# A change to a kernel

A Trainium2 kernel in raw Bass. Each change is traced through the code before it is run; then its result is given, and at the end why.

## The inputs

From the reference program:

~~~python
kernel_name = 'mk_conv_seq_d2_conv_nchw128_r2_345388'
~~~

The reference program's inputs, by name, type and shape:

~~~text
x: float32 [8, 64, 64, 64]
L0_conv_gn_g: float32 [64]
L0_conv_gn_b: float32 [64]
L0_conv_ciw: float32 [64, 64]
L0_conv_cib: float32 [64]
L0_conv_pe: float32 [1000, 64]
L0_conv_ln1g: float32 [64]
L0_conv_ln1b: float32 [64]
L0_conv_wq: float32 [64, 64]
L0_conv_bq: float32 [64]
L0_conv_wk: float32 [64, 64]
L0_conv_bk: float32 [64]
L0_conv_wv: float32 [64, 64]
L0_conv_bv: float32 [64]
L0_conv_win: float32 [192, 64]
L0_conv_bin_: float32 [192]
L0_conv_wout: float32 [64, 64]
L0_conv_bout: float32 [64]
L0_conv_ln2g: float32 [64]
L0_conv_ln2b: float32 [64]
L0_conv_w1: float32 [128, 64]
L0_conv_b1: float32 [128]
L0_conv_w2: float32 [128, 64]
L0_conv_b2: float32 [128]
L0_conv_w3: float32 [64, 128]
L0_conv_b3: float32 [64]
L0_conv_cow: float32 [64, 64]
L0_conv_cob: float32 [64]
L1_conv_w1: float32 [64, 64, 3, 3]
L1_conv_b1: float32 [64]
L1_conv_w2: float32 [64, 64, 3, 3]
L1_conv_b2: float32 [64]
~~~

## The kernel

This version passes the check below. Parts that the changes do not touch are left out, as marked.

~~~python
import concourse.bass as bass
from concourse import mybir
from contextlib import ExitStack
B, C, HW = 8, 64, 64
HEADS = 8
HD = C // HEADS
HID = 2 * C
PIX = HW * HW
TILE = 2 * HW
TILES = PIX // TILE
PAIRS = B // 2
P = 2 * C
SLOTS = HW // 2 + 1
# ... lines 14 to 20 left out
ALU, ACT, AX = mybir.AluOpType, mybir.ActivationFunctionType, mybir.AxisListType
K_ID, K_CEN, K_MEAN, K_GRP, K_END = 0, P, 2 * P, 3 * P, 4 * P
def wait(eng, sem, n):
    if isinstance(n, int) and n <= 0:
        return
    eng.wait_ge(sem, n)
def setup_weights(nc, d, top):
    with ExitStack() as ctx:
        def sb(name, shape, dt=F32):
            return ctx.enter_context(nc.sbuf_tensor(name, shape, dt))
        def ps(name, shape):
            return ctx.enter_context(nc.psum_tensor(name, shape, F32))
        def sem(name):
# ... lines 34 to 40 stand in the diff
        w2n = sb("w2n", [HID, 2, C])
        w3n = sb("w3n", [C, HID])
        binr = sb("binr", [1, 3 * C])
        ones1 = sb("ones1", [1, P])
        vec = sb("vec", [C, 12])
        pen = sb("pen", [B, C])
        pet = sb("pet", [C, B])
        cw = [sb(f"cw{k}", [C, C, TAPS * TAPS]) for k in range(2)]
        cw2 = sb("cw2", [C, TAPS * TAPS, 2, C])
# ... lines 50 to 59 stand in the diff
        outer = sb("outer", [P, 2, P])
        xst = top["xs"][:, :, :, :].rearrange("p b s w -> p (b s w)")
        st = sb("st", [P, 8, 6])
        mv = sb("mv", [P, PAIRS, 2])
# ... lines 64 to 84 stand in the diff
            rows, width = d[name].shape
            return d[name].unsqueeze(1).broadcast_to([rows, 2, width])
        def column(name):
            return d[name].rearrange("(n a) -> n a", a=1)
        core = [
            (win[:, :, :], d["L0_conv_win"].rearrange("(t o) i -> o t i", t=3)),
            (top["consts"][:, :], d["consts"][:, 0:K_GRP]), (group[:, :], d["consts"][:, K_GRP:K_END]),
            (wout2[:, :, :], twice("L0_conv_wout")), (cow2[:, :, :], twice("L0_conv_cow")),
# ... lines 93 to 99 stand in the diff
                  (BV, "L0_conv_bv"))]
# ... lines 101 to 108 stand in the diff
        taps = [(cw[k][:, :, :], d[f"L1_conv_w{k + 1}"].rearrange("o i a b -> o i (a b)")) for k in range(2)]
        all_core, all_rest = 16 * len(core), 16 * len(rest)
        at = {}
# ... lines 112 to 158 left out
        def _(dve):
            n = [0]
            def link(ins, name=None):
                n[0] += 1
                ins.then_inc(dve_done, 1)
                dve.wait_ge(dve_done, n[0])
                if name:
                    at[name] = n[0]
            def gn_chunks():
                n = yield
                done = 0
                for p in range(PAIRS):
                    dve.wait_ge(xin[p], 16)
                    for q in range(8):
# ... lines 173 to 175 left out
                        done += 1
# ... lines 177 to 195 stand in the diff
            link(dve.tensor_copy(wiT[:, :, :], pt[0][0:C, 0:3 * C].rearrange("p (t o) -> p t o", t=3)), "wiT")
            dve.wait_ge(pe_done, 2)
            for k in range(2):
                half = slice(C * k, C * k + C)
                link(dve.tensor_copy(top["woutT"][half, half], pt[1][half, 0:C]))
# ... lines 201 to 204 left out
            dve.wait_ge(pe_done, 3)
            link(dve.tensor_copy(w1raw[:, :], pt[2][:, 0:HID]))
            link(dve.tensor_copy(top["w2T"][:, :], pt[2][:, HID:2 * HID]), "w1raw")
            dve.wait_ge(pe_done, 4)
            link(dve.tensor_copy(rq[:, :], pt[3][0:C, 0:3 * C]))
# ... lines 210 to 273 stand in the diff
                act.dma_start(dst, src).then_inc(core_loaded, 16)
# ... lines 275 to 284 stand in the diff
                pool.dma_start(dst, src).then_inc(taps_loaded, 16)
            for dst, src in rest:
                pool.dma_start(dst, src).then_inc(rest_loaded, 16)
# ... lines 288 to 292 left out
        def _(pe):
            def need(name):
                pe.wait_ge(dve_done, at[name])
# ... lines 296 to 309 left out
            m.then_inc(pe_done, 1)
            need("rq")
            pe.matmul(pt[4][0:C, 0:3 * C], center[0:C, 0:C], rqg[:, :], start=True, stop=True).then_inc(pe_done, 1)
            pe.matmul(pt[5][:, 0:3 * C], reps[:, 0, :], rq[:, :], start=True, stop=False)
            for t in range(3):
# ... lines 315 to 321 stand in the diff
            need("w1raw")
            pe.matmul(pt[2][:, 0:1], cowrep[:, :, :].rearrange("p a b -> p (a b)"), vec[:, B3:B3 + 1],
                      start=True, stop=True)
            pe.matmul(pt[2][:, 8:9], w1raw[0:C, :], vec[:, LN2B:LN2B + 1], start=True, stop=True)\
                .then_inc(pe_done, 1)
            for k in range(2):
                pe.wait_ge(cw2_done, 2 * (k + 1))
                wait(pe, convf_out, BLOCKS * k)
                for ky in range(TAPS):
                    for kx in range(TAPS):
                        m = pe.transpose(pt[3 + ky][:, C * kx:C * (kx + 1)],
                                         cw2[:, TAPS * ky + kx, :, :].rearrange("p a b -> p (a b)"), ident[0:C, 0:C])
                m.then_inc(taps_mm, 1)
# ... lines 335 to 349 stand in the diff
            return ctx.enter_context(nc.sbuf_tensor(name, shape, dt))
        def ps(name, shape):
            return ctx.enter_context(nc.psum_tensor(name, shape, F32))
        def sem(name):
            return ctx.enter_context(nc.semaphore(name))
# ... lines 355 to 367 stand in the diff
# ... lines 368 to 377 left out
# ... lines 378 to 411 stand in the diff
                .broadcast_to([P, 2, B, HD, HEADS])
# ... lines 413 to 416 left out
        def p2_product(eng, k, b):
# ... lines 418 to 420 left out
            v = qkv[k][:, js, 2 * C:3 * C].rearrange("p j (h e) -> p j h e", h=HEADS).unsqueeze(2)\
                .broadcast_to([P, 2, B, HEADS, HD])
# ... lines 423 to 435 stand in the diff
            for blk in range(DUOS):
                wait(pe, p1_dve, DUOS * t + blk + 1)
# ... lines 438 to 448 left out
        def pe_av(pe, t):
            wait(pe, p2_dve, DUOS * (t + 1))
            wait(pe, gated_done, 2 * t - 1)
# ... lines 452 to 473 stand in the diff
        def pe_g(pe, t, k, e):
            if e == 1:
                wait(pe, shift_done, upto(t + 2))
            half = slice(C * e, C * e + C)
            pe.matmul((b6, b3)[e][:, :], top["w2T"][half, :], z1[k][half, :], start=True, stop=True).then_inc(g_mm, 1)
# ... lines 479 to 493 left out
        def pe_a(pe, t, e):
# ... lines 495 to 499 left out
            half = slice(C * e, C * e + C)
            pe.matmul((b4, b6)[e][:, :], top["w1T"][half, :], tn2[half, :], start=True, stop=True).then_inc(a_mm, 1)
# ... lines 502 to 511 stand in the diff
        def pe_out(pe, t, e):
            wait(pe, gated_done, 2 * t + e + 1)
# ... lines 514 to 547 stand in the diff
            act.activation(z[:, :], b4[:, :], ACT.Identity).then_inc(z_out, 1)
        def act_z1(act, t, k):
            wait(act, z1_mm, t + 1)
            act.activation(z1[k][:, :], b6[:, :], ACT.Identity, bias=cols[:, 1:2]).then_inc(z1_out, 1)
# ... lines 552 to 576 left out
        def dve_softmax_sum(dve, t):
# ... lines 578 to 583 left out
            dve.reciprocal(rden[:, :], den[:, :]).then_inc(rden_done, 1)
        def dve_attn(dve, t):
            wait(dve, rden_done, t + 1)
            wait(dve, p2_dve, DUOS * t)
# ... lines 588 to 621 stand in the diff
# ... lines 622 to 635 left out
        def dve_tn2(dve, t):
# ... lines 637 to 639 left out
            dve.tensor_tensor(tn2[:, :], b2[:, :], cen2[:, :], ALU.mult).then_inc(tn2_done, 1)
        def dve_gated(dve, t, e):
            wait(dve, a_mm, 2 * t + e + 1)
            wait(dve, gelu_out, 2 * t + e + 1)
# ... lines 644 to 733 stand in the diff
                dve_rrep(dve, t - 1)
            if cur:
                dve_p2(dve, t, k, range(1, DUOS))
            if old:
# ... lines 738 to 791 stand in the diff
        @block.tensor
        def _(pe):
# ... lines 794 to 800 stand in the diff
            dve.memset(xs[0:C, :, 0, 1:1 + HW], 0.0).then_inc(rows_zeroed, 1)
            dve.memset(xs[C:P, :, SLOTS - 1, 1:1 + HW], 0.0).then_inc(rows_zeroed, 1)
            dve.memset(xs[:, :, :, 0:PADW:PADW - 1], 0.0).then_inc(rows_zeroed, 1)
            run(dve, dve_iteration)
        @block.gpsimd
        def _(pool):
# ... lines 807 to 813 stand in the diff
        def sb(name, shape, dt=F32):
            return ctx.enter_context(nc.sbuf_tensor(name, shape, dt))
        def sem(name):
            return ctx.enter_context(nc.semaphore(name))
        QA = [(0, 7), (7, 7), (14, 7), (21, 6), (27, 6)]
        NA = len(QA)
        WIDE, CHUNK = 16, 8
        NW, NC = 2, 4
        PER_IMAGE = STEPS * NA
        RING, BANKS = 3, 4
        xs, cols = top["xs"], top["cols"]
# ... lines 825 to 937 left out
        def dve_x(dve, img, s, q):
            s0, cnt = QA[q]
            k = s * NA + q
            dve.wait_ge(flat_mm, img * PER_IMAGE + k + 1)
            parts = [(slice(0, P), s0, cnt)]
            if q == 0:
                parts = [(slice(C, P), 0, 1), (slice(0, P), 1, cnt - 1)]
            if q == NA - 1:
                parts = [(slice(0, C), SLOTS - 1, 1), (slice(0, P), s0, cnt - 1)]
            for part, p0, pc in parts:
                view = xs[part, bass.ds(img, 1), p0:p0 + pc, 1:1 + HW].rearrange("p b s w -> p (b s) w")
                m = dve.scalar_tensor_tensor(view, flat[k % BANKS][part, p0 - s0:p0 - s0 + pc, :], cols[part, 8:9], view,
                                             ALU.add, ALU.add)
            m.then_inc(x_added, 1)
# ... lines 952 to 1031 left out
def program(nc, d):
    with ExitStack() as ctx:
        def sb(name, shape, dt=F32):
            return ctx.enter_context(nc.sbuf_tensor(name, shape, dt))
        top = {
            "cols": sb("cols", [P, 9]),
            "cwh": [sb(f"cwh{k}", [P, 2, (PRODS, TAPS)[k], P], F32R) for k in range(2)],
# ... lines 1039 to 1057 stand in the diff
        conv_steps(nc, d, top)
# ... lines 1059 to 1061 left out
def kernel(**inputs):
# ... lines 1063 to 1068 left out
    for k in range(2):
        half = slice(C * k, C * k + C)
# ... lines 1071 to 1086 left out
~~~

## The check

Each version is built for the chip and then run in the instruction-level simulator with its race detector on. The run must end, and the outputs must be finite and agree with the reference within bounds. A version can fail by a data race, a semaphore race, a deadlock, NaN or inf, wrong values, a read of memory that it has not written, or a refusal by the build. The simulator fills memory that was never written with NaN and refuses most reads of bytes that still belong to an earlier tile. The race detector takes semaphore waits and drains, with what follows from them, as order. Queue order serves between TensorE's matmuls and transposes, except in the row-tile case below; on another engine it does not order a compute instruction's write after an earlier compute instruction's read, whatever the distance. It also counts as data races, when nothing orders them, two engines on one PSUM bank and 32-partition quadrant, reads included; two matmuls from different row tiles of one tiling mode into one bank and quadrant; and two Pool instructions in which different Q7 cores both read or both write the same 16 partitions, the cores being counted from each operand's start partition. A wait on an engine's compute instruction covers its earlier compute instructions. Most reads of SBUF or PSUM bytes last written under another tensor's name are refused, padding included.

## Change 1, to the kernel above

~~~diff
--- before.py
+++ after.py
@@ -34,7 +34,7 @@
             return ctx.enter_context(nc.semaphore(name))
         win = sb("win", [C, 3, C])
         wqkv = sb("wqkv", [C, 3, C])
-        ciw = sb("ciw", [C, C])
+        ciw2 = sb("ciw2", [C, 2, C])
         wout2 = sb("wout2", [C, 2, C])
         cow2 = sb("cow2", [C, 2, C])
         w1n = sb("w1n", [HID, 2, C])
@@ -50,10 +50,13 @@
         wiT = sb("wiT", [C, 3, C])
         rq = sb("rq", [C, 3 * C])
         rqg = sb("rqg", [C, 3 * C])
-        basis = sb("basis", [C, 4 * C])
+        basis = sb("basis", [C, 5 * C])
         reps = sb("reps", [C, 4, P])
         w1raw = sb("w1raw", [P, HID])
-        wall = sb("wall", [C, 4 * C])
+        wall = sb("wall", [P, 5 * C])
+        gcol = sb("gcol", [P, 2])
+        bvrow = sb("bvrow", [P, 2, C])
+        bvcol = sb("bvcol", [P, 1])
         cowrep = sb("cowrep", [C, 2, C])
         convf = sb("convf", [P, 2, TAPS, P])
         convu = sb("convu", [P, 2, PRODS, P])
@@ -64,21 +67,23 @@
         means = sb("means", [P, PAIRS])
         dev = sb("dev", [P, PAIRS])
         wvar = sb("wvar", [P, PAIRS])
-        mu = sb("mu", [C, B])
-        gvar = sb("gvar", [C, B])
-        gexp = sb("gexp", [C, B])
-        ga = sb("ga", [C, B])
-        gb = sb("gb", [C, B])
-        cvec = sb("cvec", [C, B])
-        beta = sb("beta", [B, 2, 4 * C], F32R)
+        mu = sb("mu", [P, PAIRS])
+        gvar = sb("gvar", [P, PAIRS])
+        gexp = sb("gexp", [P, PAIRS])
+        ga = sb("ga", [P, PAIRS])
+        gb = sb("gb", [P, PAIRS])
+        cvec = sb("cvec", [C, 2, B])
+        high = sb("high", [2 * B, 5 * C], F32R)
+        low = sb("low", [2 * B, 5 * C])
+        rows_of = sb("rows_of", [2 * B, 6])
         pt = [ps(f"pset{k}", [P, 512]) for k in range(8)]
         core_loaded, rest_loaded, pe_done, dve_done = sem("core_loaded"), sem("rest_loaded"), sem("pe_done"), sem("dve_done")
         taps_loaded, cw2_done, taps_mm, convf_zero = sem("taps_loaded"), sem("cw2_done"), sem("taps_mm"), sem("convf_zero")
         convf_out, outer_done, sides_done, scaled = sem("convf_out"), sem("outer_done"), sem("sides_done"), sem("scaled")
-        whi_done, wlo_done, wcat_act = sem("whi_done"), sem("wlo_done"), sem("wcat_act")
+        whi_done, wlo_done = sem("whi_done"), sem("wlo_done")
         xin = [sem(f"xin{p}") for p in range(PAIRS)]
-        rs_ready, beta_moved = sem("rs_ready"), sem("beta_moved")
-        GN_G, GN_B, LN1G, LN1B, BQ, BK, BV, CIB, B3, LN2B = range(10)
+        rs_ready = sem("rs_ready")
+        LN1G, LN1B, BQ, BK, BV, CIB, B3, LN2B = range(8)
         ident, center = top["consts"][:, K_ID:K_ID + P], top["consts"][:, K_CEN:K_CEN + P]
         group = sb("group", [P, P])
         def twice(name):
@@ -93,7 +98,7 @@
             (pen[:, :], d["L0_conv_pe"][0:B, :]),
             (wqkv[:, 0, :], d["L0_conv_wq"]), (wqkv[:, 1, :], d["L0_conv_wk"]), (wqkv[:, 2, :], d["L0_conv_wv"]),
             (w1n[:, :, :], twice("L0_conv_w1")), (w2n[:, :, :], twice("L0_conv_w2")),
-            (ciw[:, :], d["L0_conv_ciw"]), (binr[:, :], d["L0_conv_bin_"].rearrange("(a n) -> a n", a=1)),
+            (ciw2[:, :, :], twice("L0_conv_ciw")), (binr[:, :], d["L0_conv_bin_"].rearrange("(a n) -> a n", a=1)),
         ]
         core += [(vec[:, col:col + 1], column(name)) for col, name in
                  ((LN1G, "L0_conv_ln1g"), (LN1B, "L0_conv_ln1b"), (BQ, "L0_conv_bq"), (BK, "L0_conv_bk"),
@@ -101,8 +106,9 @@
         rest = [(top["cols"][C * k:C * k + C, 0:1], column("L0_conv_ln2g")) for k in range(2)]
         rest += [(w3n[:, :], d["L0_conv_w3"])]
         rest += [(vec[:, col:col + 1], column(name)) for col, name in
-                 ((B3, "L0_conv_b3"), (LN2B, "L0_conv_ln2b"), (GN_G, "L0_conv_gn_g"), (GN_B, "L0_conv_gn_b"),
-                  (CIB, "L0_conv_cib"))]
+                 ((B3, "L0_conv_b3"), (LN2B, "L0_conv_ln2b"), (CIB, "L0_conv_cib"))]
+        rest += [(gcol[C * k:C * k + C, col:col + 1], column(name)) for k in range(2)
+                 for col, name in ((0, "L0_conv_gn_g"), (1, "L0_conv_gn_b"))]
         rest += [(top["cols"][:, col:col + 1], column(name)) for col, name in ((2, "L0_conv_b1"), (3, "L0_conv_b2"))]
         rest += [(top["cols"][C * k:C * k + C, col:col + 1], column(name)) for k in range(2) for col, name in
                  ((1, "L0_conv_bout"), (4, "L0_conv_cob"), (6, "L1_conv_b1"), (7, "L1_conv_b2"))]
@@ -177,19 +183,23 @@
                         if done == n:
                             n, done = (yield), 0
                 yield
-            def low_weights(i):
-                dve.wait_ge(wcat_act, i + 1)
-                link(dve.scalar_tensor_tensor(top["wcat_lo"][0:C, i, :], wall[:, :], ga[:, i:i + 1],
-                                              top["wcat_hi"][0:C, i, :].bitcast(F32), ALU.mult, ALU.subtract))
             link(dve.memset(ones1[:, :], 1.0))
             link(dve.memset(gexp[:, :], -0.5))
             link(dve.memset(top["half"][:, :], -0.5))
-            link(dve.memset(top["xt_hi"][C:C + 1, :, :].bitcast(F32), 1.0))
-            link(dve.memset(top["xt_lo"][C:C + 1, :, :].bitcast(F32), 0.0))
+            link(dve.memset(top["resT"][:, :, :], 0.0))
             link(dve.memset(top["woutT"][:, :], 0.0), "zeros")
             stats = gn_chunks()
             next(stats)
             dve.wait_ge(core_loaded, all_core)
+            for k in range(2):
+                own = slice(B * k, B * (k + 1))
+                link(dve.reduce_sum(rows_of[:, 3 * k:3 * k + 1], ident[0:2 * B, own], AX.X))
+                for m in range(2):
+                    link(dve.reduce_sum(rows_of[:, 3 * k + 1 + m:3 * k + 2 + m], ident[0:2 * B, own][:, m::2], AX.X))
+            link(dve.tensor_tensor(top["sel"][:, :, :], ident[0:2 * B, 0:B].unsqueeze(2).broadcast_to([2 * B, B, P]),
+                                   ident[0:2 * B, B:2 * B].unsqueeze(2).broadcast_to([2 * B, B, P]), ALU.add))
+            link(dve.tensor_tensor(top["sel2"][:, :, :], top["sel"][:, 0::2, :].bitcast(F32),
+                                   top["sel"][:, 1::2, :].bitcast(F32), ALU.add))
             for k, col in enumerate((LN1B, BQ, BK, BV)):
                 link(dve.tensor_copy(reps[:, k, :], vec[:, col:col + 1].broadcast_to([C, P])))
             dve.wait_ge(pe_done, 1)
@@ -210,64 +220,73 @@
             link(dve.tensor_scalar(rqg[:, :], pt[3][0:C, 0:3 * C], vec[:, LN1G:LN1G + 1], None, ALU.mult), "rq")
             dve.wait_ge(pe_done, 6)
             link(dve.tensor_copy(basis[:, 0:C], ident[0:C, 0:C]))
+            link(dve.tensor_copy(basis[:, C:2 * C], center[0:C, 0:C]))
             for k in range(2):
-                cols = slice(C * (k + 1), C * (k + 2))
+                cols = slice(C * (k + 2), C * (k + 3))
                 link(dve.tensor_copy(basis[:, cols].rearrange("p (e h) -> p e h", h=HEADS),
                                      pt[4][0:C, C * k:C * (k + 1)].rearrange("p (h e) -> p e h", h=HEADS)))
                 link(dve.tensor_copy(top["brep"][:, C * k:C * (k + 1)].rearrange("p (e h) -> p e h", h=HEADS),
                                      pt[5][:, C * k:C * (k + 1)].rearrange("p (h e) -> p e h", h=HEADS)))
-            link(dve.tensor_copy(basis[:, 3 * C:4 * C], pt[4][0:C, 2 * C:3 * C]))
-            link(dve.tensor_copy(top["brep"][:, 2 * C:3 * C], pt[5][:, 2 * C:3 * C]), "basis")
+            link(dve.tensor_copy(basis[:, 4 * C:5 * C], pt[4][0:C, 2 * C:3 * C]), "basis")
+            for k in range(2):
+                link(dve.tensor_copy(bvrow[:, k, :], pt[5][:, 2 * C:3 * C]), "bvrow")
             dve.wait_ge(pe_done, 7)
-            link(dve.tensor_copy(wall[:, :], pt[0][0:C, 0:4 * C]), "wall")
+            link(dve.tensor_copy(wall[:, :], pt[0][:, 0:5 * C]), "wall")
+            dve.wait_ge(pe_done, 8)
+            link(dve.tensor_copy(bvcol[:, :], pt[6][:, 8:9]), "bvcol")
             stats.send(16)
             dve.wait_ge(rest_loaded, all_rest)
             link(dve.tensor_scalar(top["w1T"][:, :], w1raw[:, :], top["cols"][:, 0:1], None, ALU.mult))
-            dve.wait_ge(pe_done, 8)
+            dve.wait_ge(pe_done, 9)
+            link(dve.tensor_tensor(top["cols"][:, 1:2], pt[6][:, 16:17], top["cols"][:, 1:2], ALU.add))
+            dve.wait_ge(pe_done, 10)
             link(dve.tensor_copy(top["w3T"][:, :], pt[1][:, 0:C]))
-            dve.wait_ge(pe_done, 9)
+            dve.wait_ge(pe_done, 11)
             link(dve.tensor_tensor(top["cols"][:, 4:5], pt[2][:, 0:1], top["cols"][:, 4:5], ALU.add))
             link(dve.tensor_tensor(top["cols"][:, 2:3], pt[2][:, 8:9], top["cols"][:, 2:3], ALU.add))
             link(dve.tensor_scalar(top["cols"][:, 8:9], top["cols"][:, 7:8], H_STEP, None, ALU.mult), "small")
             stats.send(16)
             link(dve.tensor_copy(means[:, :], mv[:, :, 0]), "means")
-            dve.wait_ge(pe_done, 10)
+            dve.wait_ge(pe_done, 12)
             link(dve.tensor_tensor(dev[:, :], means[:, :], pt[6][:, 0:PAIRS], ALU.subtract))
             link(dve.tensor_tensor(dev[:, :], dev[:, :], dev[:, :], ALU.mult))
             link(dve.tensor_tensor(wvar[:, :], mv[:, :, 1], dev[:, :], ALU.add), "wvar")
-            dve.wait_ge(pe_done, 11)
-            link(dve.tensor_copy(mu[:, :].rearrange("c (p e) -> c e p", e=2),
-                                 pt[7][0:C, 0:B].rearrange("c (e p) -> c e p", e=2)))
-            link(dve.tensor_scalar(gvar[:, :].rearrange("c (p e) -> c e p", e=2),
-                                   pt[7][0:C, B:2 * B].rearrange("c (e p) -> c e p", e=2), 1e-6, None, ALU.add), "gvar")
+            link(dve.tensor_copy(mu[:, :], pt[6][:, 0:PAIRS]))
+            dve.wait_ge(pe_done, 13)
+            link(dve.tensor_scalar(gvar[:, :], pt[7][:, 0:PAIRS], 1e-6, None, ALU.add), "gvar")
             dve.wait_ge(rs_ready, 1)
-            link(dve.tensor_scalar(ga[:, :], ga[:, :], vec[:, GN_G:GN_G + 1], None, ALU.mult), "ga")
+            link(dve.tensor_scalar(ga[:, :], ga[:, :], gcol[:, 0:1], None, ALU.mult), "ga")
             link(dve.tensor_tensor(mu[:, :], mu[:, :], ga[:, :], ALU.mult))
-            link(dve.tensor_scalar(gb[:, :], mu[:, :], -1.0, vec[:, GN_B:GN_B + 1], ALU.mult, ALU.add), "gb")
-            for i in range(2):
-                low_weights(i)
-            dve.wait_ge(pe_done, 12)
-            link(dve.scalar_tensor_tensor(cvec[:, :], pt[0][0:C, 0:B], vec[:, CIB:CIB + 1], pet[:, :],
-                                          ALU.add, ALU.add), "cvec")
-            for i in range(2, 4):
-                low_weights(i)
-            dve.wait_ge(pe_done, 13)
-            link(dve.tensor_copy(beta[:, 0, :], pt[1][0:B, 0:4 * C]))
-            link(dve.tensor_tensor(beta[:, 1, :], pt[1][0:B, 0:4 * C], beta[:, 0, :].bitcast(F32), ALU.subtract), "beta")
-            for i in range(4, B):
-                low_weights(i)
+            link(dve.tensor_scalar(gb[:, :], mu[:, :], -1.0, gcol[:, 1:2], ALU.mult, ALU.add), "gb")
+            link(dve.tensor_tensor(top["wq"][:, :, :], wall[:, C:5 * C].unsqueeze(1).broadcast_to([P, PAIRS, 4 * C]),
+                                   ga[:, :].unsqueeze(2).broadcast_to([P, PAIRS, 4 * C]), ALU.mult))
+            dve.wait_ge(pe_done, 14)
+            for k in range(2):
+                for m in range(2):
+                    link(dve.scalar_tensor_tensor(cvec[:, k, m::2], pt[2 * m][0:C, 0:PAIRS], vec[:, CIB:CIB + 1],
+                                                  pet[:, m::2], ALU.add, ALU.add), "cvec")
+            for k in range(2):
+                half = slice(C * k, C * k + C)
+                link(dve.tensor_tensor(top["resT"][half, :, half], wall[half, 0:C].unsqueeze(1).broadcast_to([C, PAIRS, C]),
+                                       ga[half, :].unsqueeze(2).broadcast_to([C, PAIRS, C]), ALU.mult))
+            dve.wait_ge(pe_done, 15)
+            link(dve.tensor_copy(high[:, :], pt[1][0:2 * B, 0:5 * C]))
+            link(dve.tensor_tensor(low[:, :], pt[1][0:2 * B, 0:5 * C], high[:, :].bitcast(F32), ALU.subtract))
+            def split(out, cols, m):
+                link(dve.tensor_scalar(low[:, cols], low[:, cols], rows_of[:, 3 + m:4 + m], None, ALU.mult))
+                link(dve.scalar_tensor_tensor(out, high[:, cols].bitcast(F32), rows_of[:, m:m + 1], low[:, cols],
+                                              ALU.mult, ALU.add))
+            split(top["brow"][:, :], slice(C, 5 * C), 0)
+            link(dve.tensor_copy(low[:, C:2 * C], low[:, 0:C]))
+            link(dve.tensor_copy(high[:, C:2 * C].bitcast(F32), high[:, 0:C].bitcast(F32)))
+            for m in range(2):
+                split(top["trow"][:, C * m:C * m + C], slice(C * m, C * m + C), 1 + m)
         @block.sync
         def _(sp):
             for dst, src in core[0::2]:
                 sp.dma_start(dst, src).then_inc(core_loaded, 16)
             for p in range(PAIRS):
                 sp.dma_start(xst[:, PIX * p:PIX * (p + 1)], x_pair(p)).then_inc(xin[p], 16)
-            sp.dma_start(top["xt"][:, :, :], d["x"].rearrange("b c h w -> c b (h w)")[:, :, 0:TILE])\
-                .then_inc(top["xt_in"], 16)
-            sp.wait_ge(dve_done, at["beta"])
-            for part, weights in enumerate((top["wcat_hi"], top["wcat_lo"])):
-                sp.dma_start(weights[C:C + 1, :, :].bitcast(F32), beta[:, part, :].bitcast(F32)).then_inc(beta_moved, 16)
-            sp.wait_ge(beta_moved, 32)
         @block.scalar
         def _(act):
             for dst, src in core[1::2]:
@@ -275,10 +294,6 @@
             act.wait_ge(taps_loaded, 16 * len(taps))
             for k in range(2):
                 conv_weights_act(act, k)
-            act.wait_ge(dve_done, at["ga"])
-            for i in range(B):
-                act.activation(top["wcat_hi"][0:C, i, :], wall[:, :], ACT.Identity, scale=ga[:, i:i + 1])\
-                    .then_inc(wcat_act, 1)
         @block.gpsimd
         def _(pool):
             for dst, src in taps:
@@ -315,7 +330,13 @@
                 pe.matmul(pt[5][:, C * t:C * (t + 1)], reps[:, 1 + t, :], wiT[:, t, :], start=False, stop=False)
             pe.matmul(pt[5][:, 0:3 * C], ones1[:, :], binr[:, :], start=False, stop=True).then_inc(pe_done, 1)
             need("basis")
-            pe.matmul(pt[0][0:C, 0:4 * C], ciw[:, :], basis[:, :], start=True, stop=True).then_inc(pe_done, 1)
+            pe.matmul(pt[0][:, 0:5 * C], ciw2[:, :, :].rearrange("p a b -> p (a b)"), basis[:, :],
+                      start=True, stop=True).then_inc(pe_done, 1)
+            need("bvrow")
+            pe.matmul(pt[6][:, 8:9], bvrow[:, :, :].rearrange("p a b -> p (a b)"), ident[:, 0:1],
+                      start=True, stop=True).then_inc(pe_done, 1)
+            need("bvcol")
+            pe.matmul(pt[6][:, 16:17], top["woutT"][:, :], bvcol[:, :], start=True, stop=True).then_inc(pe_done, 1)
             need("cowT")
             pe.wait_ge(rest_loaded, all_rest)
             pe.matmul(pt[1][:, 0:C], w3n[:, :], top["cowT"][0:C, :], start=True, stop=True).then_inc(pe_done, 1)
@@ -335,15 +356,15 @@
             need("means")
             pe.matmul(pt[6][:, 0:PAIRS], group[:, :], means[:, :], start=True, stop=True).then_inc(pe_done, 1)
             need("wvar")
-            for k, src in enumerate((means, wvar)):
-                for e in range(2):
-                    m = pe.matmul(pt[7][0:C, B * k + PAIRS * e:B * k + PAIRS * (e + 1)], group[:, C * e:C * (e + 1)],
-                                  src[:, :], start=True, stop=True)
-            m.then_inc(pe_done, 1)
+            pe.matmul(pt[7][:, 0:PAIRS], group[:, :], wvar[:, :], start=True, stop=True).then_inc(pe_done, 1)
             need("gb")
-            pe.matmul(pt[0][0:C, 0:B], wall[:, 0:C], gb[:, :], start=True, stop=True).then_inc(pe_done, 1)
+            for m in range(2):
+                half = slice(C * m, C * m + C)
+                mm = pe.matmul(pt[2 * m][0:C, 0:PAIRS], wall[half, 0:C], gb[half, :], start=True, stop=True)
+            mm.then_inc(pe_done, 1)
             need("cvec")
-            pe.matmul(pt[1][0:B, 0:4 * C], cvec[:, :], basis[:, :], start=True, stop=True).then_inc(pe_done, 1)
+            pe.matmul(pt[1][0:2 * B, 0:5 * C], cvec[:, :, :].rearrange("c d b -> c (d b)"), basis[:, :],
+                      start=True, stop=True).then_inc(pe_done, 1)
 def attention_block(nc, d, top):
     with ExitStack() as ctx:
         def sb(name, shape, dt=F32):
@@ -355,13 +376,16 @@
         N = PAIRS * TILE
         S = B * B * HEADS
         DUOS = B // 2
-        raw = [sb(f"raw{k}", [P, B, 3 * C]) for k in range(2)]
-        qkv = [sb(f"qkv{k}", [P, B, 3 * C]) for k in range(2)]
+        RING = 4
+        qkv = [sb(f"qkv{k}", [P, B, 3 * C]) for k in range(RING)]
+        xa = [sb(f"xa{k}", [P, PAIRS, TILE]) for k in range(2)]
+        xz = [sb(f"xz{k}", [P, PAIRS, TILE]) for k in range(2)]
         xr = [sb(f"xr{k}", [P, B, HW]) for k in range(2)]
         prod1 = sb("prod1", [P, HD, S])
         prod2 = sb("prod2", [P, B, B * C])
-        st1 = sb("st1", [P, B, 6])
-        tiny = sb("tiny", [P, 4, B])
+        square = sb("square", [P, C])
+        sumsq = sb("sumsq", [P, B])
+        var1 = sb("var1", [P, B])
         rstd1 = sb("rstd1", [P, B])
         rstd2 = sb("rstd2", [P, B])
         var2 = sb("var2", [P, B])
@@ -378,34 +402,40 @@
         sq2 = tn2 = sb("sq2_tn2", [P, N])
         gel = [sb(f"gel{e}", [P, N]) for e in range(2)]
         gated = [sb(f"gated{e}", [P, N]) for e in range(2)]
-        q_ps = [ps(f"q_ps{k}", [P, 2, 4 * C]) for k in range(2)]
+        q_ps = ctx.enter_context(nc.psum_tensor("q_ps", [P, 2, 2, 4 * C], F32))
         b2 = ps("b2", [P, 512])
         b3 = ps("b3", [P, 512])
         b4 = ps("b4", [P, 512])
         b5 = ps("b5", [P, 512])
         b6 = ps("b6", [P, 512])
         b7 = ps("b7", [P, 512])
-        xt_in = top["xt_in"]
-        xhi_done, xlo_done, rows_zeroed = sem("xhi_done"), sem("xlo_done"), sem("rows_zeroed")
+        xa_in, xz_in = [sem("xa_in0"), sem("xa_in1")], [sem("xz_in0"), sem("xz_in1")]
+        rows_zeroed = sem("rows_zeroed")
         xr_in = [sem("xr_in0"), sem("xr_in1")]
         qkv_mm, scoresT_mm, scores_mm, av_mm = sem("qkv_mm"), sem("scoresT_mm"), sem("scores_mm"), sem("av_mm")
         z1_mm, cen2_mm, g_mm, var2_mm = sem("z1_mm"), sem("cen2_mm"), sem("g_mm"), sem("var2_mm")
         rstd2_mm, a_mm, out_mm = sem("rstd2_mm"), sem("a_mm"), sem("out_mm")
-        raw_out, scoresT_out, z_out, z1_out = sem("raw_out"), sem("scoresT_out"), sem("z_out"), sem("z1_out")
+        raw_out, scaled_out, scoresT_out, z_out, z1_out = sem("raw_out"), sem("scaled_out"), sem("scoresT_out"), sem("z_out"), sem("z1_out")
         sq2_out, cen2_out, exp_out, gelu_out = sem("sq2_out"), sem("cen2_out"), sem("exp_out"), sem("gelu_out")
-        stats_done, tiny_done, smax_done, shift_done = sem("stats_done"), sem("tiny_done"), sem("smax_done"), sem("shift_done")
-        den_done, rden_done, qkv_done, p1_dve = sem("den_done"), sem("rden_done"), sem("qkv_done"), sem("p1_dve")
+        sumsq_out, var1_done, smax_done, shift_done = sem("sumsq_out"), sem("var1_done"), sem("smax_done"), sem("shift_done")
+        den_done, rden_done, biased, p1_dve = sem("den_done"), sem("rden_done"), sem("biased"), sem("p1_dve")
         p2_dve, tn2_done, gated_done, x_done = sem("p2_dve"), sem("tn2_done"), sem("gated_done"), sem("x_done")
         var2_done = sem("var2_done")
         rstd1_done, rstd2_done, attn_done = sem("rstd1_done"), sem("rstd2_done"), sem("attn_done")
         ident, center = top["consts"][:, K_ID:K_ID + P], top["consts"][:, K_CEN:K_CEN + P]
         cmean = top["consts"][:, K_MEAN:K_MEAN + P]
         cols = top["cols"]
-        x_flat = d["x"].rearrange("b c h w -> c b (h w)")
+        x_pairs = d["x"].rearrange("(p e) c h w -> (e c) p (h w)", e=2)
+        first_row = sem("first_row")
         x_rows = d["x"].rearrange("b c h w -> c b h w")
         xs = top["xs"]
         def upto(n):
             return min(n, TILES) if isinstance(n, int) else n
+        def wait_loaded(eng, sems, t, k):
+            if isinstance(t, int):
+                eng.wait_ge(sems[k % 2], 16 * (t // 2 + 1))
+            else:
+                eng.wait_ge(sems[k % 2], (t - k % 2) * 8 + 16)
         def p1_product(eng, k, b):
             v = qkv[k]
             q = v[:, 2 * b:2 * b + 2, 0:C].rearrange("p i (e h) -> p i e h", h=HEADS).unsqueeze(2)\
@@ -423,13 +453,14 @@
             out = prod2[:, js, :].rearrange("p j (i h e) -> p j i h e", i=B, h=HEADS)
             return eng.tensor_tensor(out, a, v, ALU.mult)
         def pe_qkv(pe, t, k, g):
-            if g % 2 == 0:
-                pe.wait_ge(xlo_done, 2 * t + g // 2 + 1)
+            if g == 0:
+                wait_loaded(pe, xa_in, t, k)
             wait(pe, raw_out, 4 * t + g - 1)
             for e in range(2):
-                for n, (x, w) in enumerate((("xt_hi", "wcat_hi"), ("xt_hi", "wcat_lo"), ("xt_lo", "wcat_hi"))):
-                    m = pe.matmul(q_ps[g % 2][:, e, :], top[x][:, 2 * g + e, :], top[w][:, 2 * g + e, :],
-                                  start=(n == 0), stop=(n == 2))
+                half = slice(C * e, C * e + C)
+                pe.matmul(q_ps[:, e, g % 2, :], xa[k % 2][half, g, :], top["wq"][half, g, :], start=True, stop=False)
+            for e in range(2):
+                m = pe.matmul(q_ps[:, e, g % 2, :], top["sel"][:, 2 * g + e, :], top["brow"][:, :], start=False, stop=True)
             m.then_inc(qkv_mm, 1)
         def pe_scores_t(pe, t):
             wait(pe, tn2_done, t - 2)
@@ -452,22 +483,19 @@
             for p in range(PAIRS):
                 for j in range(B):
                     if p == PAIRS - 1 and j == B - 1:
-                        wait(pe, x_done, 4 * (t - 1))
+                        wait(pe, x_done, 2 * (t - 1))
                     m = pe.matmul(b4[:, TILE * p:TILE * (p + 1)], prod2[:, j, P * p:P * (p + 1)], ident,
                                   start=(j == 0), stop=(j == B - 1), is_transpose=True)
             m.then_inc(av_mm, 1)
-        def pe_z1(pe, t):
+        def pe_z1(pe, t, k):
             wait(pe, z_out, t + 1)
             wait(pe, gated_done, 2 * t)
-            wait(pe, tkeep_out, t + 1)
+            wait_loaded(pe, xz_in, t, k)
             pe.matmul(b6[:, :], top["woutT"][:, :], z[:, :], start=True, stop=False)
             for p in range(PAIRS):
-                m = pe.matmul(b6[:, TILE * p:TILE * (p + 1)], tkeep[:, 2 * p:2 * p + 2, :], ident,
-                              start=False, stop=(p == PAIRS - 1), is_transpose=True)
-            m.then_inc(z1_mm, 1)
-        traw = [sb(f"traw{k}", [P, B, C]) for k in range(2)]
-        tkeep = sb("tkeep", [P, B, C])
-        tkeep_out = sem("tkeep_out")
+                pe.matmul(b6[:, TILE * p:TILE * (p + 1)], top["resT"][:, p, :], xz[k % 2][:, p, :], start=False, stop=False)
+            pe.matmul(b6[:, :], top["trow"][:, :], top["sel2"][:, :, :].rearrange("r p n -> r (p n)"),
+                      start=False, stop=True).then_inc(z1_mm, 1)
         def pe_center(pe, t, k):
             wait(pe, z1_out, t + 1)
             pe.matmul(b4[:, :], center, z1[k][:, :], start=True, stop=True).then_inc(cen2_mm, 1)
@@ -502,10 +530,10 @@
         def rows(ap, r):
             return ap.rearrange("p (q r w) -> p r q w", q=PAIRS, r=2)[:, r]
         def out_of(e, r):
-            return (b5, b7)[e][C * (1 - r):C * (1 - r) + C, 0:PAIRS * HW]
+            return (b5, b7)[e][C * r:C * r + C, 0:PAIRS * HW]
         def pe_cow(pe, t, k, e):
             if isinstance(t, int):
-                wait(pe, x_done, 4 * t)
+                wait(pe, x_done, 2 * t)
             half = slice(C * e, C * e + C)
             for r in range(2):
                 pe.matmul(out_of(e, r), top["cowT"][half, :], rows(z1[k][half, :], r), start=True, stop=False)
@@ -514,34 +542,24 @@
             for r in range(2):
                 m = pe.matmul(out_of(e, r), top["w3T"][:, :], rows(gated[e][:, :], r), start=False, stop=True)
             m.then_inc(out_mm, 1)
-        def act_xhi(act, t):
-            act.wait_ge(xt_in, 16 * (t + 1))
-            wait(act, qkv_mm, 4 * t)
-            act.activation(top["xt_hi"][0:C, :, :], top["xt"][:, :, :], ACT.Identity).then_inc(xhi_done, 1)
-        def pool_xlo(pool, t):
-            pool.wait_ge(xhi_done, t + 1)
-            wait(pool, xlo_done, 2 * t)
-            for half in range(2):
-                imgs = slice(half * B // 2, (half + 1) * B // 2)
-                pool.tensor_tensor(top["xt_lo"][0:C, imgs, :], top["xt"][:, imgs, :],
-                                   top["xt_hi"][0:C, imgs, :].bitcast(F32), ALU.subtract).then_inc(xlo_done, 1)
         def act_raw(act, t, k, g):
             wait(act, qkv_mm, 4 * t + g + 1)
             if g == 0:
-                wait(act, tkeep_out, t - 1)
-                wait(act, stats_done, B * (t - 1))
-                wait(act, qkv_done, B * (t - 1))
-            act.activation(traw[k][:, 2 * g:2 * g + 2, :], q_ps[g % 2][:, :, 0:C], ACT.Identity)
-            act.activation(raw[k][:, 2 * g:2 * g + 2, :], q_ps[g % 2][:, :, C:4 * C], ACT.Identity)\
-                .then_inc(raw_out, 1)
+                wait(act, p2_dve, DUOS * (t - RING + 1))
+                wait(act, var1_done, t)
+            for e in range(2):
+                act.activation(square[:, :], q_ps[:, e, g % 2, 0:C], ACT.Square, scale=float(C) ** -0.5,
+                               accum_out=sumsq[:, 2 * g + e:2 * g + e + 1])
+            act.activation(qkv[k][:, 2 * g:2 * g + 2, :], q_ps[:, :, g % 2, C:4 * C], ACT.Identity).then_inc(raw_out, 1)
+        def act_scale(act, t, k):
+            wait(act, rstd1_done, t + 1)
+            wait(act, raw_out, 4 * (t + 1))
+            for i in range(B):
+                act.activation(qkv[k][:, i, :], qkv[k][:, i, :], ACT.Identity, scale=rstd1[:, i:i + 1]).then_inc(scaled_out, 1)
         def act_scores_t(act, t):
             wait(act, scoresT_mm, t + 1)
             wait(act, scores_mm, t)
             act.activation(scoresT[:, :, :].rearrange("p a b -> p (a b)"), b2[:, :], ACT.Identity).then_inc(scoresT_out, 1)
-        def act_keep(act, t, k):
-            wait(act, raw_out, 4 * (t + 1))
-            wait(act, z1_mm, t)
-            act.activation(tkeep[:, :, :], traw[k][:, :, :], ACT.Identity).then_inc(tkeep_out, 1)
         def act_z(act, t):
             wait(act, av_mm, t + 1)
             wait(act, z1_mm, t)
@@ -588,34 +606,16 @@
             r = rden[:, :].unsqueeze(2).broadcast_to([P, C, B])
             dve.tensor_tensor(attn[:, :].rearrange("p (g j) -> p g j", j=B),
                               exps[:, :].rearrange("p (g j) -> p g j", j=B), r, ALU.mult).then_inc(attn_done, 1)
-        def dve_stats(dve, t, k, g):
-            wait(dve, raw_out, 4 * t + g + 1)
-            if g == 0:
-                wait(dve, tiny_done, 5 * t)
-            for i in (2 * g, 2 * g + 1):
-                dve.bn_stats(st1[:, i, :], traw[k][:, i, :]).then_inc(stats_done, 1)
-        def dve_var1(dve, t, step):
-            if step == 0:
-                wait(dve, stats_done, B * (t + 1))
-                wait(dve, rstd1_done, t)
-                dve.tensor_tensor(tiny[:, 0, :], st1[:, :, 1], st1[:, :, 4], ALU.subtract).then_inc(tiny_done, 1)
-                dve.tensor_tensor(tiny[:, 1, :], st1[:, :, 2], st1[:, :, 5], ALU.add).then_inc(tiny_done, 1)
-            if step == 1:
-                wait(dve, tiny_done, 5 * t + 2)
-                dve.scalar_tensor_tensor(tiny[:, 2, :], tiny[:, 0, :], 0.25, tiny[:, 0, :], ALU.mult, ALU.mult)\
-                    .then_inc(tiny_done, 1)
-                dve.tensor_scalar(tiny[:, 1, :], tiny[:, 1, :], 1.0 / C, 1e-5, ALU.mult, ALU.add).then_inc(tiny_done, 1)
-            if step == 2:
-                wait(dve, tiny_done, 5 * t + 4)
-                dve.tensor_tensor(tiny[:, 3, :], tiny[:, 2, :], tiny[:, 1, :], ALU.add).then_inc(tiny_done, 1)
-        def dve_qkv(dve, t, k):
-            wait(dve, rstd1_done, t + 1)
-            wait(dve, p2_dve, DUOS * (t - 1))
-            for i in range(B):
-                dve.scalar_tensor_tensor(qkv[k][:, i, :], raw[k][:, i, :], rstd1[:, i:i + 1], top["brep"][:, :],
-                                         ALU.mult, ALU.add).then_inc(qkv_done, 1)
+        def dve_var1(dve, t):
+            wait(dve, raw_out, 4 * (t + 1))
+            wait(dve, rstd1_done, t)
+            dve.tensor_scalar(var1[:, :], sumsq[:, :], 1e-5, None, ALU.add).then_inc(var1_done, 1)
+        def dve_bias(dve, t, k):
+            wait(dve, scaled_out, B * (t + 1))
+            qk = qkv[k][:, :, 0:2 * C]
+            dve.tensor_tensor(qk, qk, top["brep"][:, :].unsqueeze(1).broadcast_to([P, B, 2 * C]), ALU.add).then_inc(biased, 1)
         def dve_p1(dve, t, k):
-            wait(dve, qkv_done, B * (t + 1))
+            wait(dve, biased, t + 1)
             wait(dve, scoresT_mm, t)
             for b in range(DUOS):
                 p1_product(dve, k, b).then_inc(p1_dve, 1)
@@ -644,90 +644,109 @@
             wait(dve, out_mm, 2 * t + e - 1)
             dve.scalar_tensor_tensor(gated[e][:, :], (b4, b6)[e][:, :], cols[:, 2:3], gel[e][:, :], ALU.add, ALU.mult)\
                 .then_inc(gated_done, 1)
-        def dve_x(dve, t, k, e, rs=(0, 1)):
+        def dve_x(dve, t, k, e):
             if isinstance(t, int):
-                dve.wait_ge(xr_in[k], 32 * ((t - k) // 2 + 1))
+                dve.wait_ge(xr_in[k % 2], 32 * (t // 2 + 1))
             else:
-                dve.wait_ge(xr_in[k], (t - k) * 16 + 32)
+                dve.wait_ge(xr_in[k % 2], (t - k % 2) * 16 + 32)
             wait(dve, out_mm, 2 * t + e + 1)
-            for r in rs:
-                half = slice(C * (1 - r), C * (1 - r) + C)
-                dve.scalar_tensor_tensor(
-                    xs[half, e::2, bass.ds(t + r, 1), 1:1 + HW].rearrange("p q s w -> p q (s w)"),
-                    out_of(e, r).rearrange("p (q w) -> p q w", q=PAIRS), cols[half, 4:5], xr[k][half, e::2, :],
-                    ALU.add, ALU.add).then_inc(x_done, 1)
+            parts = [(slice(0, P), t)]
+            if isinstance(t, int) and t == 0:
+                parts = [(slice(0, C), SLOTS - 1), (slice(C, P), 0)]
+            for part, slot in parts:
+                m = dve.scalar_tensor_tensor(
+                    xs[part, e::2, bass.ds(slot, 1), 1:1 + HW].rearrange("p q s w -> p q (s w)"),
+                    (b5, b7)[e][part, 0:PAIRS * HW].rearrange("p (q w) -> p q w", q=PAIRS), cols[part, 4:5],
+                    xr[k % 2][part, e::2, :], ALU.add, ALU.add)
+            m.then_inc(x_done, 1)
         def pool_rstd1(pool, t):
-            wait(pool, tiny_done, 5 * t + 5)
-            wait(pool, qkv_done, B * t)
-            pool.tensor_tensor(rstd1[:, :], tiny[:, 3, :], top["half"][:, :], ALU.pow).then_inc(rstd1_done, 1)
+            wait(pool, var1_done, t + 1)
+            wait(pool, scaled_out, B * t)
+            pool.tensor_tensor(rstd1[:, :], var1[:, :], top["half"][:, :], ALU.pow).then_inc(rstd1_done, 1)
         def pool_rstd2(pool, t):
             wait(pool, var2_done, t + 1)
             wait(pool, rrep_done, t)
             pool.tensor_tensor(rstd2[:, :], var2[:, :], top["half"][:, :], ALU.pow).then_inc(rstd2_done, 1)
-        def sp_xt(sp, t):
-            wait(sp, xlo_done, 2 * t)
-            src = x_flat[:, :, bass.ds(t * TILE, TILE)]
-            sp.dma_start(top["xt"][:, :, :], src).then_inc(xt_in, 16)
+        def tile_rows(t, r):
+            if isinstance(t, int):
+                return bass.ds((2 * t - 1 + r) % HW, 1)
+            return bass.ds(t * 2 - 1 + r, 1)
+        def load_tile(sp, dst, t, done):
+            if isinstance(t, int) and t == 0:
+                for r in range(2):
+                    m = sp.dma_start(dst[:, :, HW * r:HW * (r + 1)],
+                                     x_pairs[:, :, (HW - 1) * HW * (1 - r):(HW - 1) * HW * (1 - r) + HW])
+                    if r == 0:
+                        m.then_inc(first_row, 16)
+                    else:
+                        m.then_inc(done, 16)
+            else:
+                sp.dma_start(dst[:, :, :], x_pairs[:, :, bass.ds(t * TILE - HW, TILE)]).then_inc(done, 16)
+        def sp_xa(sp, t, k):
+            wait(sp, qkv_mm, 4 * (t - 1))
+            load_tile(sp, xa[k % 2], t, xa_in[k % 2])
+        def sp_xz(sp, t, k):
+            wait(sp, z1_mm, t - 1)
+            load_tile(sp, xz[k % 2], t, xz_in[k % 2])
         def sp_xr(sp, t, k):
-            wait(sp, x_done, 4 * (t - 1))
+            wait(sp, x_done, 2 * (t - 1))
             for r in range(2):
-                half = slice(C * (1 - r), C * (1 - r) + C)
-                sp.dma_start(xr[k][half, :, :],
-                             x_rows[:, :, bass.ds(2 * t + r, 1), :].rearrange("c b r w -> c b (r w)")).then_inc(xr_in[k], 16)
-        def pe_iteration(pe, t, k, new, mid, cur, old, last):
+                half = slice(C * r, C * r + C)
+                sp.dma_start(xr[k % 2][half, :, :],
+                             x_rows[:, :, tile_rows(t, r), :].rearrange("c b r w -> c b (r w)")).then_inc(xr_in[k % 2], 16)
+        def pe_iteration(pe, t, k, ahead, new, mid, cur, old, last):
             if mid:
                 pe_scores_t(pe, t + 1)
-            if new:
-                pe_qkv(pe, t + 2, k, 0)
+            if ahead:
+                pe_qkv(pe, t + 3, k + 3, 0)
             if old:
                 pe_rstd2(pe, t - 1)
             if mid:
                 pe_scores(pe, t + 1)
-            if new:
-                pe_qkv(pe, t + 2, k, 1)
-                pe_qkv(pe, t + 2, k, 2)
+            if ahead:
+                pe_qkv(pe, t + 3, k + 3, 1)
             if old:
                 pe_a(pe, t - 1, 0)
                 pe_a(pe, t - 1, 1)
-            if new:
-                pe_qkv(pe, t + 2, k, 3)
+            if ahead:
+                pe_qkv(pe, t + 3, k + 3, 2)
             if cur:
                 pe_av(pe, t)
+            if ahead:
+                pe_qkv(pe, t + 3, k + 3, 3)
             if old:
-                pe_cow(pe, t - 1, 1 - k, 0)
-                pe_cow(pe, t - 1, 1 - k, 1)
+                pe_cow(pe, t - 1, 1 - k % 2, 0)
+                pe_cow(pe, t - 1, 1 - k % 2, 1)
             if cur:
-                pe_z1(pe, t)
+                pe_z1(pe, t, k)
             if old:
                 pe_out(pe, t - 1, 0)
                 pe_out(pe, t - 1, 1)
             if cur:
-                pe_center(pe, t, k)
-                pe_g(pe, t, k, 0)
-                pe_g(pe, t, k, 1)
+                pe_center(pe, t, k % 2)
+                pe_g(pe, t, k % 2, 0)
+                pe_g(pe, t, k % 2, 1)
                 pe_var2(pe, t)
-        def act_iteration(act, t, k, new, mid, cur, old, last):
-            if cur:
-                act_keep(act, t, k)
+        def act_iteration(act, t, k, ahead, new, mid, cur, old, last):
+            if new:
+                act_scale(act, t + 2, (k + 2) % RING)
             if mid:
                 act_scores_t(act, t + 1)
-            if new:
-                act_raw(act, t + 2, k, 0)
-                act_raw(act, t + 2, k, 1)
+            if ahead:
+                act_raw(act, t + 3, (k + 3) % RING, 0)
+                act_raw(act, t + 3, (k + 3) % RING, 1)
             if mid:
                 act_exp(act, t + 1)
-            if new:
-                act_raw(act, t + 2, k, 2)
-                act_raw(act, t + 2, k, 3)
-            if not isinstance(t, int) or t + 3 < TILES:
-                act_xhi(act, t + 3)
+            if ahead:
+                act_raw(act, t + 3, (k + 3) % RING, 2)
+                act_raw(act, t + 3, (k + 3) % RING, 3)
             if cur:
                 act_z(act, t)
-                act_z1(act, t, k)
+                act_z1(act, t, k % 2)
                 act_center(act, t)
                 act_gelu(act, t, 0)
                 act_gelu(act, t, 1)
-        def dve_iteration(dve, t, k, new, mid, cur, old, last):
+        def dve_iteration(dve, t, k, ahead, new, mid, cur, old, last):
             if cur:
                 dve_p2(dve, t, k, range(0, 1))
             if old:
@@ -738,54 +757,45 @@
                 dve_tn2(dve, t - 1)
             if mid:
                 dve_softmax_max(dve, t + 1)
-            if new:
-                dve_stats(dve, t + 2, k, 0)
-                dve_stats(dve, t + 2, k, 1)
             if old:
                 dve_gated(dve, t - 1, 0)
                 dve_gated(dve, t - 1, 1)
             if last:
-                dve_x(dve, t - 2, k, 0, (0,))
+                dve_x(dve, t - 2, k, 0)
+                dve_x(dve, t - 2, k, 1)
             if new:
-                dve_stats(dve, t + 2, k, 2)
-                dve_stats(dve, t + 2, k, 3)
-            for step in range(3):
-                if new:
-                    dve_var1(dve, t + 2, step)
-                if last:
-                    dve_x(dve, t - 2, k, *((0, (1,)), (1, (0,)), (1, (1,)))[step])
+                dve_bias(dve, t + 2, (k + 2) % RING)
             if mid:
                 dve_softmax_sum(dve, t + 1)
+                dve_attn(dve, t + 1)
+            if ahead:
+                dve_var1(dve, t + 3)
             if new:
-                dve_qkv(dve, t + 2, k)
-            if mid:
-                dve_attn(dve, t + 1)
-            if new:
-                dve_p1(dve, t + 2, k)
+                dve_p1(dve, t + 2, (k + 2) % RING)
             if cur:
                 dve_var2(dve, t)
-        def pool_iteration(pool, t, k, new, mid, cur, old, last):
+        def pool_iteration(pool, t, k, ahead, new, mid, cur, old, last):
             if old:
                 pool_rstd2(pool, t - 1)
-            if new:
-                pool_xlo(pool, t + 2)
-            if new:
-                pool_rstd1(pool, t + 2)
-        def sp_iteration(sp, t, k, new, mid, cur, old, last):
+            if ahead:
+                pool_rstd1(pool, t + 3)
+        def sp_iteration(sp, t, k, ahead, new, mid, cur, old, last):
             if not isinstance(t, int) or t + 4 < TILES:
-                sp_xt(sp, t + 4)
+                sp_xa(sp, t + 4, k + 4)
             if cur:
                 sp_xr(sp, t, k)
+            if not isinstance(t, int) or 0 <= t + 2 < TILES:
+                sp_xz(sp, t + 2, k + 2)
         def run(eng, iteration):
             def peeled(t):
-                exists = [0 <= u < TILES for u in (t + 2, t + 1, t, t - 1, t - 2)]
-                iteration(eng, t, t % 2, *exists)
+                exists = [0 <= u < TILES for u in (t + 3, t + 2, t + 1, t, t - 1, t - 2)]
+                iteration(eng, t, t % RING, *exists)
             first, last = 4, TILES - 4
-            for t in range(-2, first):
+            for t in range(-3, first):
                 peeled(t)
-            with eng.Fori(first // 2, last // 2) as pair:
-                for k in range(2):
-                    iteration(eng, pair * 2 + k, k, True, True, True, True, True)
+            with eng.Fori(first // RING, last // RING) as ring:
+                for k in range(RING):
+                    iteration(eng, ring * RING + k, k, True, True, True, True, True, True)
             for t in range(last, TILES + 2):
                 peeled(t)
         block = ctx.enter_context(nc.Block())
@@ -794,7 +804,6 @@
             run(pe, pe_iteration)
         @block.scalar
         def _(act):
-            act_xhi(act, 0)
             run(act, act_iteration)
         @block.vector
         def _(dve):
@@ -807,7 +816,7 @@
             run(pool, pool_iteration)
         @block.sync
         def _(sp):
-            sp_xt(sp, 1)
+            sp_xa(sp, 0, 0)
             run(sp, sp_iteration)
 def conv_steps(nc, d, top):
     with ExitStack() as ctx:
@@ -1039,19 +1048,18 @@
             "cwl": [sb(f"cwl{k}", [P, 2, (PRODS, TAPS)[k], P], F32R) for k in range(2)],
             "xs": sb("xs", [P, B, SLOTS, PADW]),
         }
-        top["xt_in"] = ctx.enter_context(nc.semaphore("xt_in"))
         with ExitStack() as inner:
             def sbi(name, shape, dt=F32):
                 return inner.enter_context(nc.sbuf_tensor(name, shape, dt))
             top.update({
                 "consts": sbi("consts", [P, K_GRP]),
                 "half": sbi("half", [P, B]),
-                "xt": sbi("xt", [C, B, TILE]),
-                "xt_hi": sbi("xt_hi", [C + 1, B, TILE], F32R), "xt_lo": sbi("xt_lo", [C + 1, B, TILE], F32R),
-                "wcat_hi": sbi("wcat_hi", [C + 1, B, 4 * C], F32R), "wcat_lo": sbi("wcat_lo", [C + 1, B, 4 * C], F32R),
+                "wq": sbi("wq", [P, PAIRS, 4 * C]), "resT": sbi("resT", [P, PAIRS, P]),
+                "sel": sbi("sel", [2 * B, B, P], F32R), "sel2": sbi("sel2", [2 * B, PAIRS, P], F32R),
+                "brow": sbi("brow", [2 * B, 4 * C], F32R), "trow": sbi("trow", [2 * B, P], F32R),
                 "woutT": sbi("woutT", [P, P]), "cowT": sbi("cowT", [P, C]),
                 "w1T": sbi("w1T", [P, HID]), "w2T": sbi("w2T", [P, HID]), "w3T": sbi("w3T", [HID, C]),
-                "brep": sbi("brep", [P, 3 * C]),
+                "brep": sbi("brep", [P, 2 * C]),
             })
             setup_weights(nc, d, top)
             attention_block(nc, d, top)
~~~

### Trace

1. Hunks in order.
 - Setup buffers: `ciw2`, `basis` [C,5C], `wall` [P,5C], `gcol`, `bvrow`, `bvcol`; group-norm vectors become [P,PAIRS]; `cvec` [C,2,B]; new `high`, `low`, `rows_of`. `wcat_act` and `beta_moved` are dropped.
 - Loads: `ciw` doubled, `gn_g`/`gn_b` go to `gcol`.
 - Setup DVE: memset of `resT`; `rows_of`, `sel`, `sel2`; `pe_done` thresholds shift to 15; `wq`, `resT`, `brow`, `trow` are formed.
 - Setup SP, ACT: the `xt` load, the beta moves and the `wcat_hi` loop go.
 - Setup PE: new matmuls into `pt[6]` columns 8 and 16, one into `pt[7]`, two into `pt[0]` and `pt[2]`.
 - Attention buffers: `qkv` ring of 4, `xa`, `xz`, `square`, `sumsq`, `var1`; `q_ps` becomes one tensor [P,2,2,4C]; new semaphores, `first_row` among them.
 - `pe_qkv`, `pe_z1`, `act_raw`, `act_scale`, `dve_var1`, `dve_bias`, `dve_x`, the SP loads and the schedules are rewritten. The loop starts at t = -3 and unrolls by 4. `brep` shrinks to 2C.

2. Setup `pe_done` count. The old tally was 7 for the `ciw` product, 8 for w3, 9 for small, 10 means, 11 wvar, 12 gb, 13 cvec. Two increments are added after 7 (`bvrow`, `bvcol`), so w3 is 10, small 11, means 12, wvar 13, gb 14, cvec 15. The DVE waits are 7, 8, 9, 10, 11, 12, 13, 14, 15. They match.

3. Setup PSUM. Could PE write bank `pt[6]` column 16 while DVE reads column 8? `need("bvcol")` precedes that matmul and is the number of the DVE copy. The taps transposes into `pt[3..5]` follow `need("bvrow")`, which covers the last reads of `pt[5]` and, being later, those of `pt[4]`. The copy of `mu` from `pt[6]` comes after `pe_done` 12, and PE next writes `pt[7]`. The two gb matmuls use rows 0-63 into `pt[0]` and rows 64-127 into `pt[2]`, different banks. `wall` was read out of `pt[0]` before, and "small" out of `pt[2]` before, both under `need("gb")`. No conflict here.

4. New operands. `resT` is memset whole, then its diagonal halves are written; `sel`, `sel2`, `brow`, `trow` and `wq` are written before the setup ends. The bvcol product picks `bvrow[0, m]` through `ident[:, 0:1]`, which is the replicated value. Each is written under the name it is read by.

5. SBUF space. `raw` (12 KiB) leaves and two more `qkv` (12 KiB) come; `xa` and `xz` add 8 KiB, while `xt`, `xt_hi`, `xt_lo`, `wcat_hi`, `wcat_lo`, `traw` and `tkeep` free far more. PSUM: `q_ps` is 2·2·256·4 = 4096 bytes, 2 banks, plus b2 to b7: 8 banks. It fits.

6. Layout of `q_ps`. Indices are [P, e, g%2, column]. The stride of e is 2·256·4 = 2048 bytes, one bank; the stride of g%2 is 1024 bytes, half a bank. Before, `q_ps[g % 2]` was a tensor, so even and odd groups lay in separate banks. Now both parities share both banks. Each matmul's 256 columns stay inside one bank, and a `start=True` on one half clears bits only when the other half's group is complete in PE order, so the sums survive.

7. Question: can PE write group g while ScalarE reads group g-1? `pe_qkv` does `wait(pe, raw_out, 4 * t + g - 1)`. `raw_out` reaches 4t+g when group g-1 has been evacuated, so the wait covers groups up to g-2 only. Tile 0:
 - g=0: wait on -1, skipped. PE fills columns 0-255 of banks 0 and 1; `qkv_mm` = 1.
 - ScalarE: `act_raw` g=0 waits for `qkv_mm` ≥ 1, then runs `ACT.Square` on `q_ps[:, e, 0, 0:C]` and an Identity on `q_ps[:, :, 0, C:4 * C]`, in banks 0 and 1 over all 128 partitions.
 - PE g=1: wait on 0, which `wait` skips. It writes `q_ps[:, e, 1, :]`, banks 0 and 1, all quadrants.
 At t=-3 only `ahead` is true, so nothing else stands between g=0 and g=1 on PE. The write and the reads are unordered on one bank and quadrant. The Trainium skill, in its PSUM page, says to guard by bank × quadrant, since disjoint columns of a bank still collide.

8. Does a later trip close it? For t=4, tile 7: between `pe_qkv(…, 0)` and `pe_qkv(…, 1)` stand `pe_rstd2` and `pe_scores`. ScalarE issues `act_scores_t` before `act_raw` 0, so `scoresT_out` does not cover that read. Groups 1 and 2 have `pe_a` between them, which concerns the older tile. The g=2 wait is 4t+1, covering group 0 and not group 1. Nothing shown orders the pair in the steady state either.

9. Row tiles. The two `xa` matmuls use rows 0-63 and 64-127 but banks 0 and 1; the `sel` matmuls contract 16 rows from partition 0, a smaller tile and thus another tiling mode. That is not the counted form of conflict.

10. Tile 0 load. `load_tile` issues two DMAs. The r=0 one writes `dst[:, :, 0:64]` and increments `first_row`; the r=1 one increments `done`. No added line waits for `first_row`, and the name is new, so its waits would be in the diff. `wait_loaded` for tile 0 waits for `xa_in[0]` ≥ 16, the second DMA alone. The Trainium skill's DMA page says that DMAs of one queue are not ordered in completion. PE's read of `xa[0][half, 0, :]` includes columns 0-63, so it is not ordered after the first DMA. The same holds for `xz[0]`. This is a second race.

11. Parity and load counts. Tile 0 uses `xa[0]`; at t=-3, k=1, `sp_xa` takes tile 1 with k+4=5, buffer 1; PE takes k+3=4, buffer 0. In the loop the wait is (t-k%2)·8+16: tile 8 gives 80 = 16·5, its fifth load. It matches.

12. x_done. `dve_x` increments once per e, also at t=0 where `m` is the second part. That gives 2 per tile; `pe_av`, `pe_cow` and `sp_xr` use 2. At t=0 the parts are rows 0-63 into slot 32 and rows 64-127 into slot 0, the wrapped image row 63 and row 0. This agrees with `tile_rows`.

13. Progress. PE qkv(0) needs `xa`; ScalarE raw(0) needs `p2_dve` ≤ 0; `dve_var1(0)` needs `raw_out` 4; the pool then gives `rstd1`, and `act_scale(0)` at t=-2 follows; `dve_bias` then needs `scaled_out` 8. `act_raw` for tile 4 needs `p2_dve` 4, from tile 0's p2. No cycle appears in the start.

14. Forecast. The setup should hold, and the kernel should reach attention tile 0. There two unordered pairs are present on every schedule: the split row load behind `first_row`, and PE's group 1 writes against ScalarE's group 0 reads in the shared banks of `q_ps`. Both are data races; the bank conflict rests on the plainest arithmetic and recurs in every tile.

Verdict before the run: it fails with a data race (chance of passing: 4 in 100).

### Result

The version failed with a data race.

~~~text
PsumBankConflict: PSUM bank conflict (core 0): Activation READ(q_ps) and the earlier PE WRITE(q_ps) both use PSUM bank 0, partitions 0-31, and nothing orders them: the earlier instruction is PE instruction #51 and engine Activation is only synchronized with PE instructions through #50.
Prior Instruction I-477 :  PE Matmult out=[dt.float32@q_ps_set+256:[[1024, 128], [1, 256]]] in=[dt.float32@wq_set+256:[[1024, 64], [1, 256]], dt.float32@xa0_set+128:[[512, 64], [1, 128]]] start_tensor_calc=True stop_tensor_calc=False tile_size=(64, 128) tile_position=(0, 0) 
Current Instruction I-2302 : ACT Activation wait:S[qkv_mm]>=1 out=[dt.float32@square_set:[[64, 128], [1, 64]], dt.float32@sumsq_set:[[8, 128], [1, 1]]] in=[dt.float32@q_ps_set:[[1024, 128], [1, 64]], 0, 0.125, 0] func=ActivationFunctionType.Square 
~~~

## Trying a fix

Step 7: Activation's `Square` read of `q_ps` columns 0-63 meets PE's group 1 write at +256, instruction #51; `qkv_mm` 1 covers only #50. PE must wait for every earlier evacuation, keeping the row tiles in separate banks. Step 10's uncounted `first_row` load needs a wait too.

~~~diff
--- before.py
+++ after.py
@@ -456,5 +456,5 @@
             if g == 0:
                 wait_loaded(pe, xa_in, t, k)
-            wait(pe, raw_out, 4 * t + g - 1)
+            wait(pe, raw_out, 4 * t + g)
             for e in range(2):
                 half = slice(C * e, C * e + C)
@@ -679,4 +679,5 @@
                     if r == 0:
                         m.then_inc(first_row, 16)
+                        sp.wait_ge(first_row, 16 if done is xa_in[0] else 32)
                     else:
                         m.then_inc(done, 16)
~~~

With `4 * t + g`, group g is written only after `raw_out` counts group g-1, so PE and ScalarE alternate on both banks. ScalarE's group g-1 needs no later PE group, so no cycle appears. SP now issues tile 0's second row load after the first has landed, so `done` covers both; the counts 16 and 32 follow the order of the `xa` and `xz` loads. A fault in the left-out parts remains possible. Chance of passing: 77 in 100.

The patched version failed with a data race.

~~~text
RaceCondition: Single-core race (core 0)
WRITE(square) without proper synchronization with prior op WRITE(square) which is Activation instruction #32, but this WRITE is only synchronized with Activation instructions through #31.
Prior Instruction I-2299 : ACT Activation wait:S[qkv_mm]>=1 out=[dt.float32@square_set:[[64, 128], [1, 64]], dt.float32@sumsq_set:[[8, 128], [1, 1]]] in=[dt.float32@q_ps_set:[[1024, 128], [1, 64]], 0, 0.125, 0] func=ActivationFunctionType.Square 
Current Instruction I-2300 : ACT Activation out=[dt.float32@square_set:[[64, 128], [1, 64]], dt.float32@sumsq_set+1:[[8, 128], [1, 1]]] in=[dt.float32@q_ps_set+512:[[1024, 128], [1, 64]], 0, 0.125, 0] func=ActivationFunctionType.Square 
~~~

### A second try, on top of the first

The first fault is gone: ScalarE's reads of `q_ps` now pass, and another fault that the first hid shows. For tile 0, group 0, `act_raw` issues two `ACT.Square` instructions, e=0 and e=1. Both write the whole of `square`, while `sumsq` gets columns 0 and 1. The second has no wait, so ScalarE is known complete only through #31 and the first is #32. The added buffer `square` of [P, C] set this off, and every later pair and group repeats it. A repair needs separate bytes, or a wait or an explicit drain between the writes. One row per image, `2 * g + e`, needs no wait inside a tile. Across tiles `var1_done` orders reuse, because `dve_var1` waits for all four `raw_out` counts of the tile before.

~~~diff
--- before.py
+++ after.py
@@ -384,5 +384,5 @@
         prod1 = sb("prod1", [P, HD, S])
         prod2 = sb("prod2", [P, B, B * C])
-        square = sb("square", [P, C])
+        square = sb("square", [P, B, C])
         sumsq = sb("sumsq", [P, B])
         var1 = sb("var1", [P, B])
@@ -549,5 +549,5 @@
                 wait(act, var1_done, t)
             for e in range(2):
-                act.activation(square[:, :], q_ps[:, e, g % 2, 0:C], ACT.Square, scale=float(C) ** -0.5,
+                act.activation(square[:, 2 * g + e, :], q_ps[:, e, g % 2, 0:C], ACT.Square, scale=float(C) ** -0.5,
                                accum_out=sumsq[:, 2 * g + e:2 * g + e + 1])
             act.activation(qkv[k][:, 2 * g:2 * g + 2, :], q_ps[:, :, g % 2, C:4 * C], ACT.Identity).then_inc(raw_out, 1)
~~~

The eight squares of a tile now write eight disjoint rows, and group 0 of the next tile waits for `var1_done`, which follows all of them. `square` grows from 256 to 2048 bytes per partition, less than the removed buffers free by the printed shapes. No wait or count changes, so no new deadlock arises. The run stopped at the first tile, so a later race or wrong value may still be hidden. Chance of passing: 76 in 100.

The patched version passed the check.

The run confirms both repairs together; the patched version was not run on a chip. `4 * t + g` and the separate `square` rows cure the two faults, but PE can no longer fill group g while ScalarE evacuates group g-1, so the two parities of `q_ps`, though both still written, no longer give any overlap. Try 1's "`first_row` load needs a wait too" is false: the increment of `done` covers that load, and the added wait is unneeded order.

## Why change 1 failed

The rule is that two engines must be ordered on one PSUM bank and 32-partition quadrant, even at disjoint columns. The check and the PSUM page both state it. Before the change the same wait was enough, because `q_ps[g % 2]` was a separate one-bank tensor.

The second fault's rule is the check's: on ScalarE, queue order does not order two writes of the same bytes. The change brought `square` in. No printed line reads it, so the second try removes the overlap that the check counts and changes no printed result.

A chip would be harmed by the bank conflict where the accesses overlap. The PSUM page reports `PSUM_COLLISION` and mostly wrong read data for a TensorE write against a ScalarE read.

The trace in hindsight. Steps 6 and 7 decided the first fault, naming the same pair as the message.

No step asked about the two `ACT.Square` writes into one `square`. Step 7 met the instruction as a reader of `q_ps` only, and step 14's list of races lacks this one.

Step 10 is false in "This is a second race", and step 14 repeats it as "two unordered pairs". Both DMAs leave the same queue with the same leading dims, so they use the same engines. By the DMA page each engine's semaphore write lands after all its earlier writes, so 16 on `xa_in[0]` covers the first row too. The patched version adds a wait there, so its pass does not test the point.

Step 8 spoke of `pe_scores`, whose waits are left out.

To carry over. When separate PSUM tensors are merged into one, compute the byte stride of each index: a double-buffer index with a step below 2048 bytes can put both buffers in one bank, and then a wait that lags by one group no longer suffices. Look also at outputs that nobody reads: two writes of the same scratch bytes need an order too.
